# A change to a kernel

A Trainium2 kernel in Tile for eight cores. Each change is traced through the code before it is run; then its result is given, and at the end why.

## The inputs

From the reference program:

~~~python
kernel_name = 'mk_seq_postln_d1_jaxref_r8_39c0b5'
~~~

The reference program's inputs, by name, type and shape, before any split over the cores:

~~~text
L0_attn_x: bfloat16 [1, 2048, 128]
L0_attn_W_dq: bfloat16 [64, 128]
L0_attn_W_uq: bfloat16 [128, 64]
L0_attn_W_dkv: bfloat16 [64, 128]
L0_attn_W_uk: bfloat16 [128, 64]
L0_attn_W_uv: bfloat16 [128, 64]
L0_attn_W_o: bfloat16 [128, 128]
L0_ffn_w_router: bfloat16 [128, 8]
L0_ffn_wi: bfloat16 [8, 128, 512]
L0_ffn_wo: bfloat16 [8, 512, 128]
~~~

## The kernel

This version passes the check below.

~~~python
from concourse import mybir
import concourse.bass as bass
F32 = mybir.dt.float32
BF = mybir.dt.bfloat16
F16 = mybir.dt.float16
I32 = mybir.dt.int32
U32 = mybir.dt.uint32
ALU = mybir.AluOpType
AF = mybir.ActivationFunctionType
AX = mybir.AxisListType
ET = mybir.EngineType
RG = [list(range(8))]
SCALE = 8.0 ** -0.5
EPS = 1e-5
CAP = 80.0
HEAD = 155.0
TOP = 212.0
def input_shard_spec():
    return {"L0_attn_W_o": (("core_a", "core_b", "hbm"), None)}
def exchange(tc, o, i, **k):
    with tc.collective(replica_groups=RG, shared_outs=[o], sems=1) as cc:
        (r,) = cc.sems
        inc = cc.remote_dma_broadcast_einops(o, i, remote_sem=r, **k)
        cc.wait_inc(r, inc, acquire=[o])
def kernel(tc, ins, outs):
    nc = tc.nc
    with tc.sbuf_pool(name="const", bufs=1) as cp, tc.sbuf_pool(name="work", bufs=1) as wp, \
            tc.psum_pool(name="ps", bufs=1) as ps:
        with tc.manual_schedule(engines={ET.PE, ET.Activation, ET.DVE}):
            body(tc, nc, ins, outs[0], cp, wp, ps)
def body(tc, nc, ins, out, cp, wp, ps):
    x = ins["L0_attn_x"]
    V_, A_, T_, G_ = nc.vector, nc.scalar, nc.tensor, nc.gpsimd
    def sb(shape, dt, name):
        return cp.tile(shape, dt, name=name)
    def tmp(shape, dt, name, bufs=2):
        return wp.tile(shape, dt, name=name, tag=name, bufs=bufs)
    cnt = [0]
    def bank(i):
        return ps.tile([128, 512], F32, name=f"bank{i}", tag=f"bank{i}", bufs=1, offset=2048 * i)
    def pair():
        i = cnt[0] % 3
        cnt[0] += 1
        return i
    def stile():
        i = pair()
        return ps.tile([128, 2, 512], F32, name=f"pair{i}", tag=f"pair{i}", bufs=1, offset=4096 * i)
    def stwo():
        i = pair()
        return bank(2 * i), bank(2 * i + 1)
    def mtile():
        return bank(7)
    iop = sb([128, 1], I32, "iop")
    ioc = sb([128, 128], F32, "ioc")
    wuq = sb([128, 64], BF, "wuq")
    wuk = sb([128, 64], BF, "wuk")
    wuv = sb([128, 64], BF, "wuv")
    wdq = sb([64, 128], BF, "wdq")
    wdkv = sb([64, 128], BF, "wdkv")
    wo_s = sb([16, 128], BF, "wo_s")
    xt = sb([128, 2, 8, 128], BF, "xt")
    warm = sb([128, 128], BF, "warm")
    A_.preload_act_table_set("natural_log_exp_and_others")
    nc.sync.dma_start(out=wuq[:], in_=ins["L0_attn_W_uq"][:, :])
    nc.sync.dma_start(out=wuk[:], in_=ins["L0_attn_W_uk"][:, :])
    nc.sync.dma_start(out=wdq[:], in_=ins["L0_attn_W_dq"][:, :])
    nc.sync.dma_start(out=wdkv[:], in_=ins["L0_attn_W_dkv"][:, :])
    for hf in range(2):
        nc.sync.dma_start(out=xt[:, hf], in_=x[0, 1024 * hf:1024 * hf + 1024, :].rearrange("(p j) c -> p j c", j=8))
    V_.memset(warm[:], 0.5)
    G_.iota(iop[:], [[0, 1]], base=0, channel_multiplier=1)
    G_.iota(ioc[:], [[1, 128]], base=0, channel_multiplier=0, allow_small_or_imprecise_dtypes=True)
    G_.dma_start(out=wo_s[:], in_=ins["L0_attn_W_o"][:, :])
    G_.dma_start(out=wuv[:], in_=ins["L0_attn_W_uv"][:, :])
    pid_v = V_.partition_id()
    pid_g = G_.partition_id()
    pid_s = nc.sync.partition_id()
    iopf = sb([128, 1], F32, "iopf")
    V_.tensor_copy(iopf[:], iop[:])
    idf = sb([128, 128], F32, "idf")
    V_.tensor_scalar(idf[:], ioc[:], iopf[:, 0:1], None, ALU.is_equal)
    idb = sb([128, 128], BF, "idb")
    V_.tensor_copy(idb[:], idf[:])
    PH = sb([128, 4, 32], F16, "PH")
    PL = sb([128, 4, 32], F16, "PL")
    G_.memset(PH[:], 0.0)
    G_.memset(PL[:], 0.0)
    wdqs = sb([64, 16], F32, "wdqs")
    G_.tensor_copy(wdqs[:], wdq[:, bass.ds(pid_g * 16, 16)])
    wdkv32 = sb([64, 128], F32, "wdkv32")
    G_.tensor_copy(wdkv32[:], wdkv[:])
    CP = sb([128, 4, 4, 128], F16, "CP")
    G_.memset(CP[:, 1], 0.0)
    V = sb([128, 16, 2, 17], F32, "V")
    VB = sb([128, 16, 2, 17], BF, "VB")
    G_.memset(V[:, :, :, 8:16], 0.0)
    G_.memset(V[:, :, :, 16:17], 1.0)
    G_.memset(VB[:, :, :, 16:17], 1.0)
    qmi = sb([128, 1], I32, "qmi")
    V_.tensor_single_scalar(qmi[:], iop[:], 31, ALU.bitwise_and)
    qm = sb([128, 1], F32, "qm")
    V_.tensor_copy(qm[:], qmi[:])
    row0 = sb([128, 1], F32, "row0")
    t0 = sb([128, 1], F32, "t0")
    t1 = sb([128, 1], F32, "t1")
    mnk = sb([128, 1], F32, "mnk")
    mnq = sb([128, 1], F32, "mnq")
    idh = sb([128, 128], F16, "idh")
    hkm = sb([128, 2, 128], F16, "hkm")
    hm = sb([128, 2], F32, "hm")
    hbi = sb([128, 1], I32, "hbi")
    hb = sb([128, 1], F32, "hb")
    WSC = bank(6)
    def keep_warm(n, cols=512, dst=None):
        for _ in range(n):
            T_.matmul((WSC if dst is None else dst)[:, 0:cols], warm[:],
                      warm[:].unsqueeze(1).to_broadcast([128, cols // 128, 128]), start=True, stop=True)
    keep_warm(5)
    keep_warm(1, 128)
    m = mtile()
    T_.matmul(m[0:64, 0:128], wuq[:], idb[:], start=True, stop=True)
    T_.matmul(m[0:64, 128:192], wuq[:], wuk[:], start=True, stop=True)
    keep_warm(2)
    U = sb([64, 64], F32, "U")
    V_.tensor_copy(U[:], m[0:64, 128:192])
    uqs = sb([64, 16], BF, "uqs")
    V_.tensor_copy(uqs[:], m[0:64, bass.ds(pid_v * 16, 16)])
    V_.tensor_single_scalar(row0[:], qm[:], 0.0, ALU.is_equal)
    V_.tensor_single_scalar(t0[:], qm[:], 9.0, ALU.is_ge)
    V_.tensor_single_scalar(t1[:], qm[:], 17.0, ALU.is_ge)
    V_.tensor_single_scalar(hbi[:], iop[:], 5, ALU.logical_shift_right)
    V_.tensor_single_scalar(mnq[:], t1[:], -1.0, ALU.mult)
    V_.tensor_sub(mnk[:], t1[:], t0[:])
    V_.tensor_copy(hb[:], hbi[:])
    w = mtile()
    T_.matmul(w[0:64, 64:80], U[:], wdqs[:], start=True, stop=True)
    T_.matmul(w[:, 0:16], wdq[:], uqs[:], start=True, stop=True)
    keep_warm(1)
    kv = sb([64, 16], F32, "kv")
    V_.tensor_copy(kv[:], w[0:64, 64:80])
    V_.tensor_add(mnk[:], mnk[:], row0[:])
    for h in range(2):
        V_.tensor_single_scalar(hm[:, h:h + 1], hb[:], float(h), ALU.is_equal)
    V_.tensor_copy(idh[:], idf[:])
    T_.matmul(w[:, 16:32], wdkv32[:], kv[:], start=True, stop=True)
    w4 = w[:, 0:32].rearrange("p (g d) -> p g d", g=4).unsqueeze(2).to_broadcast([128, 4, 3, 8])
    PH4 = PH[:, :, 1:25].rearrange("p g (a d) -> p g a d", a=3)
    PL4 = PL[:, :, 1:25].rearrange("p g (a d) -> p g a d", a=3)
    V_.tensor_copy(PH4, w4)
    V_.tensor_tensor(PL4, w4, PH4, ALU.subtract)
    xT = sb([128, 2048], BF, "xT")
    def transpose_x(g, dst):
        hf, lo = g // 2, 64 * (g % 2)
        sv = dst.rearrange("c (p j) -> c j p", j=8)
        for j in range(8):
            T_.matmul(sv[:, j, :], xt[lo:lo + 64, hf, j, :], idb[lo:lo + 64, lo:lo + 64], start=True, stop=True)
    QA = sb([128, 2048], F16, "QA")
    KA = sb([128, 2048], F16, "KA")
    WT = {0: PH, 1: PL}
    def project(dst, qk, G):
        cols = slice(512 * G, 512 * G + 512)
        for n in range(2):
            for par in range(2):
                T_.matmul(dst[64 * par:64 * par + 64, :],
                          WT[n][:, 2 * qk:2 * qk + 2, :].rearrange("p h c -> p (h c)"), xT[:, cols],
                          start=n == 0, stop=n == 1)
    kxs = []
    def norm_a(blocks, nv):
        nb = len(blocks)
        for n_, blk in enumerate(blocks):
            T_.matmul(nv[:, 32 * n_:32 * n_ + 32], xT[:, 128 * blk:128 * blk + 128], PH[:, :, 1:9],
                      start=True, stop=True)
        sq = tmp([128, 8, 32], F32, "sq")
        return sq, nb
    def norm_b(sq, nb):
        n2 = tmp([128, 4, nb], F32, f"n2{nb}")
        V_.reduce_sum(n2[:].rearrange("p g b -> p b g"), sq[:, 0:nb].rearrange("p b (g d) -> p b g d", g=4), axis=AX.X)
        return n2
    def norm_c(n2, nb, nv):
        T_.matmul(nv[0:2 * nb, 256:384], n2[:, 2:4, :].rearrange("p h b -> p (h b)"), idf[:], start=True, stop=True)
        km = tmp([16, 1], F32, "km")
        V_.reduce_max(km[0:2 * nb], nv[0:2 * nb, 256:384], axis=AX.X)
        return km
    def norm_d(km, nb, nv):
        T_.matmul(nv[:, 384:384 + 2 * nb], km[0:2 * nb, 0:1].to_broadcast([2 * nb, 128]), idf[0:2 * nb, 0:2 * nb],
                  start=True, stop=True)
        kx = sb([128, 2], F32, f"kx{len(kxs)}")
        V_.reduce_max(kx[:], nv[:, 384:384 + 2 * nb].rearrange("p (h b) -> p h b", h=2), axis=AX.X)
        if kxs:
            V_.tensor_tensor(kx[:], kx[:], kxs[-1][:], ALU.max)
        kxs.append(kx)
    def norm_e(n2, nb):
        b9 = tmp([128, 8, 2], F32, "b9")
        V_.scalar_tensor_tensor(b9[:, 0:nb], n2[:, 0:2, :].rearrange("p h b -> p b h"), 9.05,
                                kxs[-1][:].unsqueeze(1).to_broadcast([128, nb, 2]), ALU.mult, ALU.mult)
        bi = tmp([128, 8, 2], I32, "bi")
        V_.tensor_single_scalar(bi[:, 0:nb], b9[:, 0:nb].bitcast(I32), 1, ALU.logical_shift_right)
        bs = tmp([128, 8, 2], I32, "bs")
        V_.tensor_single_scalar(bs[:, 0:nb], bi[:, 0:nb], 0x1FC00000, ALU.add)
        return bs
    def sample(G, hq, dst):
        for i in range(1 if G == 0 else 0, 4):
            T_.matmul(dst[:, 128 * i:128 * i + 128], hq[:, 128 * i:128 * i + 128], hkm[:, :, 0:64],
                      start=True, stop=True)
    def sample0(hq, dst):
        T_.matmul(dst[:, 0:256], hq[:, 0:128], hkm[:].rearrange("p h k -> p (h k)"), start=True, stop=True)
        for h in range(2):
            T_.matmul(dst[:, 128 * h:128 * h + 128], idb[:], negm[:], start=False, stop=True, skip_group_check=True)
    def ref_max(cm, dst, i0):
        V_.reduce_max(cm[:, i0:4].rearrange("p i h -> p (i h)"),
                      dst[:, 128 * i0:512].rearrange("p (i h k) -> p (i h) k", i=4 - i0, h=2), axis=AX.X)
    def ref_place(G, cm, bs, b0):
        i0 = 1 if G == 0 else 0
        cr = tmp([128, 4, 2], F32, "cr")
        V_.scalar_tensor_tensor(cr[:, i0:4], bs[:].bitcast(F32)[:, b0 + i0:b0 + 4, :], -3 * (TOP + HEAD), cm[:, i0:4],
                                ALU.add, ALU.max)
        if i0:
            V_.tensor_copy(cr[:, 0, :], cm[:, 0, :])
        V_.tensor_scalar(CP[:, G].rearrange("p i (a h z) -> p i a h z", a=2, h=2)[:, :, :, :, 0],
                         cr[:].unsqueeze(2).to_broadcast([128, 4, 2, 2]), -1.0 / 3, -HEAD, ALU.mult, ALU.add)
    def place_ref(G, dst):
        for i in range(4):
            T_.matmul(dst[:, 128 * i:128 * i + 128], CP[:, G, i, :], idh[:], start=False, stop=True,
                      skip_group_check=True)
    def low(dst, hi, mn, src):
        V_.scalar_tensor_tensor(dst, hi, mn[:, 0:1], src, ALU.mult, ALU.add)
    def hik(dst, src, act):
        if act:
            A_.activation(dst, src, AF.Identity, bias=row0[:, 0:1])
        else:
            V_.tensor_scalar(dst, src, row0[:, 0:1], None, ALU.add)
    def hiq(dst, src, act):
        if act:
            A_.activation(dst, src, AF.Copy)
        else:
            V_.tensor_copy(dst, src)
    def qc(G):
        return slice(512 * G, 512 * G + 512)
    WVh = sb([128, 16], F16, "WVh")
    WVl = sb([128, 16], F16, "WVl")
    woT = sb([128, 16], BF, "woT")
    kvv = sb([64, 16], F32, "kvv")
    def value_weights_a(m):
        T_.matmul(m[:, 0:16], wo_s[:], idb[0:16, 0:16], start=True, stop=True)
        A_.activation(woT[:], m[:, 0:16], AF.Copy)
    def value_weights_b(m):
        T_.matmul(m[0:64, 16:32], wuv[:], woT[:], start=True, stop=True)
        A_.activation(kvv[:], m[0:64, 16:32], AF.Copy)
    def value_weights_c(m):
        T_.matmul(m[:, 32:48], wdkv32[:], kvv[:], start=True, stop=True)
        A_.activation(WVh[:], m[:, 32:48], AF.Copy)
        V_.tensor_tensor(WVl[:], m[:, 32:48], WVh[:], ALU.subtract)
    negm = sb([128, 128], BF, "negm")
    negT = sb([128, 128], BF, "negT")
    hk0 = sb([128, 512], F16, "hk0")
    hk1 = sb([128, 512], F16, "hk1")
    hq0 = sb([128, 512], F16, "hq0")
    hq1 = sb([128, 512], F16, "hq1")
    hk2 = sb([128, 512], F16, "hk2")
    hq2 = sb([128, 512], F16, "hq2")
    bk0, bq1, bx0, bx1, bx2, bx3 = bank(0), bank(1), bank(2), bank(3), bank(4), bank(5)
    bw = mtile()
    nv = WSC
    transpose_x(0, bx0[:])
    transpose_x(1, bx1[:])
    value_weights_a(bw)
    A_.activation(xT[:, 0:512], bx0[:], AF.Copy)
    V_.tensor_copy(xT[:, 512:1024], bx1[:])
    project(bk0[:], 1, 0)
    sq, nb = norm_a(range(8), nv)
    A_.activation(sq[:].rearrange("p b c -> p (b c)"), nv[:, 0:256], AF.Square)
    n2 = norm_b(sq, 8)
    project(bq1[:], 0, 1)
    transpose_x(2, bx2[:])
    for h in range(2):
        A_.activation(hkm[:, h, :], bk0[:, 0:128], AF.Copy, scale=hm[:, h:h + 1])
    hik(hk0[:], bk0[:], True)
    hiq(hq1[:], bq1[:], False)
    transpose_x(3, bx3[:])
    km = norm_c(n2, 8, nv)
    A_.activation(xT[:, 1024:1536], bx2[:], AF.Copy)
    bk1 = bank(2)
    project(bk1[:], 1, 1)
    ms = mtile()
    sample(1, hq1, ms[:])
    norm_d(km, 8, nv)
    A_.activation(xT[:, 1536:2048], bx3[:], AF.Copy)
    hik(hk1[:], bk1[:], True)
    cm1 = tmp([128, 4, 2], F32, "cm")
    ref_max(cm1, ms, 0)
    bs = norm_e(n2, 8)
    ref_place(1, cm1, bs, 4)
    b0_, bk2, b2_ = bank(3), bank(4), bank(5)
    project(b0_[:], 0, 0)
    hiq(hq0[:], b0_[:], True)
    project(bk2[:], 1, 2)
    hik(hk2[:], bk2[:], True)
    low(KA[:, qc(0)], hk0[:], mnk, bk0[:])
    place_ref(1, bq1[:])
    low(QA[:, qc(1)], hq1[:], mnq, bq1[:])
    low(KA[:, qc(1)], hk1[:], mnk, bk1[:])
    project(b2_[:], 0, 2)
    hiq(hq2[:], b2_[:], True)
    bw = mtile()
    value_weights_b(bw)
    value_weights_c(bw)
    sel = sb([128, 18], F32, "sel")
    mT = sb([128, 128], F32, "mT")
    W15 = sb([128, 15, 128], BF, "W15")
    Wp = sb([128, 8, 128], BF, "Wp")
    onesb = sb([128, 128], BF, "onesb")
    epst = sb([128, 1], F32, "epst")
    wr = sb([128, 8], BF, "wr")
    wr32 = sb([128, 8], F32, "wr32")
    wrc = sb([128, 8], F32, "wrc")
    cen = sb([128, 128], F32, "cen")
    xo = sb([128, 2, 128], BF, "xo")
    wi = sb([128, 8, 512], BF, "wi")
    wo = sb([128, 8, 4, 128], BF, "wo")
    nc.sync.dma_start(out=xo[:], in_=x[0, :, :].rearrange("(T p r) c -> p T r c", T=2, r=8)[:, :, bass.ds(pid_s, 1), :])
    nc.sync.dma_start(out=wr[:], in_=ins["L0_ffn_w_router"][:, :])
    for hh in range(2):
        nc.sync.dma_start(out=wi[:, 4 * hh:4 * hh + 4, :],
                          in_=ins["L0_ffn_wi"][4 * hh:4 * hh + 4].rearrange("e h f -> h e f"))
        nc.sync.dma_start(out=wo[:, 4 * hh:4 * hh + 4, :, :],
                          in_=ins["L0_ffn_wo"][4 * hh:4 * hh + 4].rearrange("e (p f) h -> p e f h", f=4))
    G_.memset(CP[:, 0], 0.0)
    G_.tensor_scalar(negm[:], ioc[:], iopf[:, 0:1], -1e30, ALU.is_gt, ALU.mult)
    G_.tensor_scalar(negT[:], ioc[:], iopf[:, 0:1], -1e30, ALU.is_lt, ALU.mult)
    G_.tensor_scalar(mT[:], ioc[:], iopf[:, 0:1], None, ALU.is_ge)
    G_.memset(CP[:, 2:4], 0.0)
    G_.memset(epst[:], EPS)
    strict = sb([128, 128], BF, "strict")
    G_.tensor_scalar(strict[:], ioc[:], iopf[:, 0:1], None, ALU.is_gt)
    G_.tensor_copy(W15[:, 0:8, :], strict[:].unsqueeze(1).to_broadcast([128, 8, 128]))
    incl = sb([128, 128], BF, "incl")
    G_.tensor_copy(incl[:], mT[:])
    G_.tensor_copy(W15[:, 8:15, :], incl[:].unsqueeze(1).to_broadcast([128, 7, 128]))
    G_.tensor_copy(Wp[:].rearrange("p s q -> p (s q)"),
                   W15[:].rearrange("p s q -> p (s q)")[:, bass.ds(pid_g * 128, 1024)])
    G_.memset(onesb[:], 1.0)
    G_.tensor_copy(wr32[:], wr[:])
    G_.tensor_single_scalar(cen[:], idf[:], 1.0 / 128, ALU.subtract)
    tgt = sb([128, 1], F32, "tgt")
    def consts():
        V_.tensor_scalar(hbi[:], iop[:], 5, 1, ALU.logical_shift_right, ALU.bitwise_and)
        V_.tensor_copy(hb[:], hbi[:])
        V_.tensor_single_scalar(tgt[:], qm[:], 8.0, ALU.is_ge)
        V_.scalar_tensor_tensor(qm[:], tgt[:], -8.0, qm[:], ALU.mult, ALU.add)
        V_.scalar_tensor_tensor(tgt[:], hb[:], 9.0, qm[:], ALU.mult, ALU.add)
        V_.scalar_tensor_tensor(tgt[:], t1[:], -100.0, tgt[:], ALU.mult, ALU.add)
        V_.tensor_scalar(sel[:], ioc[:, 0:18], tgt[:, 0:1], None, ALU.is_equal)
    def router_const():
        m = mtile()
        T_.matmul(m[:, 0:8], cen[:], wr32[:], start=True, stop=True)
        V_.tensor_copy(wrc[:], m[:, 0:8])
    def values(b0, nb, m=None):
        m = mtile() if m is None else m
        for n_ in range(nb):
            blk = b0 + n_
            for n, W_ in enumerate((WVh, WVl)):
                T_.matmul(m[:, 16 * n_:16 * n_ + 16], xT[:, 128 * blk:128 * blk + 128], W_[:], start=n == 0, stop=n == 1)
        V_.tensor_copy(V[:, b0:b0 + nb, :, 0:8], m[:, 0:16 * nb].rearrange("p (b h d) -> p b h d", b=nb, h=2))
        G_.tensor_copy(VB[:, b0:b0 + nb, :, 0:8], V[:, b0:b0 + nb, :, 0:8])
        G_.tensor_tensor(VB[:, b0:b0 + nb, :, 8:16], V[:, b0:b0 + nb, :, 0:8], VB[:, b0:b0 + nb, :, 0:8], ALU.subtract)
    st = {}
    def late_q1(G):
        m = mtile()
        hq_ = tmp([128, 512], F16, "hql", 2)
        project(m[:], 0, G)
        hiq(hq_[:], m[:], False)
        st["hq%d" % G] = hq_
    def late_q2(G):
        m = mtile()
        project(m[:], 0, G)
        place_ref(G, m[:])
        low(QA[:, qc(G)], st["hq%d" % G][:], mnq, m[:])
    def late_k(G):
        m = mtile()
        hk_ = tmp([128, 512], F16, "hkl", 1)
        project(m[:], 1, G)
        hik(hk_[:], m[:], False)
        low(KA[:, qc(G)], hk_[:], mnk, m[:])
    def late_sample(G, bs_, b0):
        cm = tmp([128, 4, 2], F32, "cm")
        m = mtile()
        sample(G, st["hq%d" % G], m[:])
        ref_max(cm, m, 1 if G == 0 else 0)
        if G == 0:
            st["cm0"] = cm
        else:
            ref_place(G, cm, st["bs"] if bs_ is None else bs_, b0)
    def group0_sample0():
        m = mtile()
        sample0(st["hq0"], m)
        cm = st["cm0"]
        V_.reduce_max(cm[:, 0, :], m[:, 0:256].rearrange("p (h k) -> p h k", h=2), axis=AX.X)
        ref_place(0, cm, bs, 0)
    def keys12():
        low(KA[:, qc(2)], hk2[:], mnk, bk2[:])
    def late_norm_a():
        m = WSC
        sq, nb = norm_a(range(8, 16), m[:])
        nqk = tmp([128, 256], F32, "nqk")
        V_.tensor_copy(nqk[:], m[:, 0:256])
        G_.tensor_tensor(sq[:].rearrange("p b c -> p (b c)"), nqk[:], nqk[:], ALU.mult)
        st["sq2"] = sq
    def late_norm_c():
        st["n2"] = norm_b(st["sq2"], 8)
        st["km"] = norm_c(st["n2"], 8, WSC)
    def late_norm_d():
        norm_d(st["km"], 8, WSC)
        st["bs"] = norm_e(st["n2"], 8)
        st["yt"] = WSC
    def units(G):
        full = [[[(j, 0, 512, 0)], [(j + 1, 0, 512, 0)]] for j in range(0, 4 * G, 2)]
        return full + [[[(4 * G, 0, 512, 0)], [(4 * G + 1, 128, 384, 0)]],
                       [[(4 * G + 2, 256, 256, 0), (4 * G + 3, 384, 128, 256)]]]
    def scores(G, unit):
        ts = [stile() for _ in unit]
        for t, tile_ in zip(ts, unit):
            for (j, off, wdt, col) in tile_:
                for h in range(2):
                    r = 32 * (2 * (j % 2) * (len(tile_) == 1) + h)
                    T_.matmul(t[:, h, col:col + wdt], KA[r:r + 32, 128 * j:128 * j + 128],
                              QA[r:r + 32, 512 * G + off:512 * G + off + wdt], start=True, stop=True)
                if j == 0 and G == 0:
                    for h in range(2):
                        T_.matmul(t[:, h, 0:128], idb[:], negT[:], start=False, stop=True, skip_group_check=True)
        Ps = []
        for t, tile_ in zip(ts, unit):
            wtot = sum(c[2] for c in tile_)
            P = tmp([128, 2, 512], F32, "P", 9)
            A_.activation(P[:, :, 0:wtot], t[:, :, 0:wtot], AF.Exp, scale=SCALE)
            Ps.append(P)
        return Ps
    def mask(G, unit, Ps, last):
        for P, tile_ in zip(Ps, unit):
            for (j, off, wdt, col) in tile_:
                if j >= 4 * G and j > 0:
                    (V_ if last else G_).tensor_tensor(P[:, :, col:col + 128], P[:, :, col:col + 128],
                                                       mT[:].unsqueeze(1).to_broadcast([128, 2, 128]), ALU.mult)
    def halves(Ps):
        out_ = []
        for n_, P in enumerate(Ps):
            Lo = tmp([128, 2, 512], BF, "Lo", 6)
            (G_, V_)[n_].tensor_tensor(Lo[:], P[:], P[:].bitcast(BF)[:, :, 1::2], ALU.subtract)
            out_.append(Lo)
        return out_
    def pv(G, unit, Ps, Ls):
        yt = st["yt"]
        if Ls is None:
            for P, tile_ in zip(Ps, unit):
                for (j, off, wdt, col) in tile_:
                    for h in range(2):
                        r = 32 * (2 * (j % 2) + h)
                        T_.matmul(yt[r:r + 17, off:off + wdt], V[:, j, h, :], P[:, h, col:col + wdt],
                                  start=j < 2, stop=j >= 4 * G + 2)
            return
        for n_ in range(2):
            for P, Lo, tile_ in zip(Ps, Ls, unit):
                (j, off, wdt, col), = tile_
                for h in range(2):
                    r = 32 * (2 * (j % 2) + h)
                    src = Lo[:, h, :] if n_ else P[:].bitcast(BF)[:, h, 1::2]
                    T_.matmul(yt[r:r + 17, :], VB[:, j, h, :], src, start=j < 2 and n_ == 0, stop=False)
    Y = sb([128, 2, 8, 16], F32, "Y")
    def finish_a(G, last):
        ysb = tmp([128, 512], F32, "ysb")
        yt = st["yt"]
        if last:
            A_.activation(ysb[:], yt[:], AF.Copy)
        else:
            V_.tensor_copy(ysb[:], yt[:])
        if G == 1:
            V_.memset(yt[64:128, 0:128], 0.0)
        st["ysb"] = ysb
    def finish_b(G):
        b = G % 2
        ysb = st["ysb"]
        m = mtile()
        mv = m[:, 0:144].rearrange("p (s c) -> p s c", s=8)
        yv = ysb[:].rearrange("p (t s) -> p s t", s=8)
        for a in range(2):
            for S in range(8):
                p0 = 64 * b + 32 * a
                T_.matmul(mv[p0:p0 + 32, S, :], yv[:, S, 32 * a:32 * a + 32], sel[:], start=True, stop=True)
        rng = slice(64 * b, 64 * b + 64)
        mvh = mv[rng].rearrange("p s (h c) -> p s h c", h=2)
        rec = tmp([128, 8, 2], F32, "rec")
        V_.reciprocal(rec[rng], mvh[:, :, :, 8])
        yn = tmp([128, 8, 16], F32, "yn")
        V_.tensor_tensor(yn[rng].rearrange("p s (h d) -> p s h d", h=2), mvh[:, :, :, 0:8],
                         rec[rng].unsqueeze(3).to_broadcast([64, 8, 2, 8]), ALU.mult)
        exchange(tc, Y[rng, G // 2], yn[rng], rearrange="R p S c -> S p R c")
    def ln_stats(z, name):
        s6 = tmp([128, 6], F32, name + "s")
        V_.bn_stats(s6[:], z)
        mv = tmp([128, 2], F32, name + "m")
        V_.bn_aggr(mv[:], s6[:])
        lnv = tmp([128, 1], F32, name + "l")
        A_.activation(lnv[:], mv[:, 1:2], AF.Ln, bias=epst[:, 0:1])
        r = tmp([128, 1], F32, name + "r")
        A_.activation(r[:], lnv[:], AF.Exp, scale=-0.5)
        return mv, r
    def ln_apply(dst, z, mv, r):
        V_.tensor_scalar(dst, z, mv[:, 0:1], r[:, 0:1], ALU.subtract, ALU.mult)
    x1 = sb([128, 2, 128], F32, "x1")
    OUT = sb([128, 2, 128], BF, "OUT")
    ALLO = sb([128, 2, 8, 128], BF, "ALLO")
    mo = [dict(), dict()]
    def moe_z(T):
        z = tmp([128, 128], F32, "z")
        V_.tensor_add(z[:], Y[:, T].rearrange("p r c -> p (r c)"), xo[:, T, :])
        m = mtile()
        T_.matmul(m[:, 0:128], z[:], idf[:], start=True, stop=True)
        mo[T].update(z=z, zm=m)
    def moe_zT(T):
        zT = tmp([128, 128], F32, "zT")
        V_.tensor_copy(zT[:], mo[T]["zm"][:, 0:128])
        m = mtile()
        T_.matmul(m[:, 0:8], zT[:], wrc[:], start=True, stop=True)
        mo[T]["lgs"] = m
    def moe_route(T):
        lg = mo[T]["lgs"]
        mx = tmp([128, 8], F32, "mx")
        ix = tmp([128, 8], U32, "ix")
        V_.max_with_indices(mx[:], ix[:], lg[:, 0:8])
        ixf = tmp([128, 2], F32, "ixf")
        V_.tensor_copy(ixf[:], ix[:, 0:2])
        mk = tmp([128, 2, 8], BF, "mk")
        V_.tensor_tensor(mk[:], ioc[:, 0:8].unsqueeze(1).to_broadcast([128, 2, 8]),
                         ixf[:].unsqueeze(2).to_broadcast([128, 2, 8]), ALU.is_equal)
        MA = tmp([128, 8, 16], BF, "MA")
        exchange(tc, MA[:], mk[:].rearrange("p k e -> p (k e)"), repeat="R p c -> S p R c")
        mo[T]["lnm"], mo[T]["lnr"] = ln_stats(mo[T]["z"][:], "ln1")
        ln_apply(x1[:, T, :], mo[T]["z"][:], mo[T]["lnm"], mo[T]["lnr"])
        m = mtile()
        T_.matmul(m[:, 0:128], x1[:, T, :], idf[:], start=True, stop=True)
        xTb = tmp([128, 128], BF, "xTb")
        if T == 1:
            A_.activation(xTb[:], m[:, 0:128], AF.Copy)
        else:
            V_.tensor_copy(xTb[:], m[:, 0:128])
        mo[T].update(MA=MA, mk=mk, mx=mx, xTb=xTb)
    def moe_gates(T):
        mx, mk, r = mo[T]["mx"], mo[T]["mk"], mo[T]["lnr"]
        nmx = tmp([128, 1], F32, "nmx")
        V_.tensor_scalar(nmx[:], mx[:, 0:1], r[:, 0:1], -1.0, ALU.mult, ALU.mult)
        ex = tmp([128, 8], F32, "ex")
        sm = tmp([128, 1], F32, "sm")
        A_.activation(ex[:], mx[:], AF.Exp, bias=nmx[:, 0:1], scale=r[:, 0:1], accum_out=sm[:])
        rs = tmp([128, 1], F32, "rs")
        V_.reciprocal(rs[:], sm[:])
        gt = tmp([128, 2], F32, "gt")
        V_.tensor_scalar(gt[:], ex[:, 0:2], rs[:, 0:1], None, ALU.mult)
        gm = tmp([128, 2, 8], F32, "gm")
        V_.tensor_tensor(gm[:], mk[:], gt[:].unsqueeze(2).to_broadcast([128, 2, 8]), ALU.mult)
        mo[T]["gm"] = gm
    def moe_pos(T):
        MA, gm = mo[T]["MA"], mo[T]["gm"]
        pos = mtile()
        for k in range(8):
            T_.matmul(pos[:, 0:16], Wp[:, k, :], MA[:, 7 - k, :], start=k == 0, stop=False)
        for k in range(8):
            T_.matmul(pos[:, 8:16], onesb[:], MA[:, k, 0:8], start=False, stop=k == 7)
        cb2 = tmp([128, 16], F32, "cb2")
        V_.scalar_tensor_tensor(cb2[:], pos[:, 0:16], CAP, gm[:].rearrange("p k e -> p (k e)"), ALU.is_lt, ALU.mult)
        cb = tmp([128, 8], F32, "cb")
        V_.tensor_add(cb[:], cb2[:, 0:8], cb2[:, 8:16])
        mo[T]["cb"] = cb
    def ffn_in(T, e, hp, act):
        for f in range(4):
            T_.matmul(hp[:, 128 * f:128 * f + 128], wi[:, e, f::4], mo[T]["xTb"][:], start=True, stop=True)
        hT = tmp([128, 512], BF, "hT", 6)
        if act:
            A_.activation(hT[:], hp, AF.Relu)
        else:
            V_.tensor_relu(hT[:], hp)
        mo[T]["h%d" % e] = hT
    def ffn_out(T, e, o):
        hT = mo[T]["h%d" % e]
        for f in range(4):
            T_.matmul(o, hT[:, 128 * f:128 * f + 128], wo[:, e, f, :], start=f == 0, stop=f == 3)
    def combine(T, e, o):
        if e == 0:
            mo[T]["acc"] = tmp([128, 128], F32, "acc")
        acc = mo[T]["acc"]
        V_.scalar_tensor_tensor(acc[:], o, mo[T]["cb"][:, e:e + 1], x1[:, T, :] if e == 0 else acc[:], ALU.mult, ALU.add)
    def moe_end(T):
        acc = mo[T]["acc"]
        mv, r = ln_stats(acc[:], "ln2")
        ln_apply(OUT[:, T, :], acc[:], mv, r)
        exchange(tc, ALLO[:, T], OUT[:, T, :], repeat="R p c -> S p R c")
        nc.sync.dma_start(out=out[0, 1024 * T:1024 * T + 1024, :].rearrange("(p r) c -> p (r c)", r=8),
                          in_=ALLO[:, T].rearrange("p r c -> p (r c)"))
    def ffn0_in(e):
        m = mtile()
        ffn_in(0, e, m[:], False)
    def ffn0_out(*es):
        m = mtile()
        for n_, e in enumerate(es):
            ffn_out(0, e, m[:, 128 * n_:128 * n_ + 128])
        for n_, e in enumerate(es):
            combine(0, e, m[:, 128 * n_:128 * n_ + 128])
    def L(f, *a):
        return lambda: f(*a)
    steps = [(G, u) for G in (1, 0, 2, 3) for u in units(G)]
    st["hq0"], st["hq2"] = hq0, hq2
    fills = {
        0: ([late_norm_a, keys12, L(values, 0, 8)], [L(late_sample, 0, bs, 0)]),
        1: ([late_norm_c, group0_sample0], [late_norm_d]),
        2: ([L(late_q2, 0)], [L(late_sample, 2, None, 0)]),
        3: ([L(late_q2, 2)], [L(values, 8, 8), consts]),
        4: ([router_const], [L(late_q1, 3)]),
        5: ([L(late_k, 3)], []),
        6: ([L(finish_b, 1)], [L(late_sample, 3, None, 4)]),
        7: ([L(late_q2, 3)], []),
        8: ([L(finish_b, 0)], []),
        10: ([L(moe_z, 0)], [L(moe_zT, 0)]),
        11: ([L(moe_route, 0)], [L(moe_gates, 0)]),
        12: ([L(ffn0_in, 0)], [L(ffn0_in, 1)]),
        13: ([L(moe_pos, 0)], [L(ffn0_out, 0, 1)]),
        14: ([L(finish_b, 2)], [L(ffn0_in, 2)]),
        15: ([L(ffn0_in, 3)], [L(ffn0_out, 2, 3)]),
        16: ([L(ffn0_in, 4)], [L(ffn0_in, 5)]),
        17: ([L(ffn0_out, 4, 5)], [L(ffn0_in, 6)]),
        18: ([L(ffn0_in, 7)], [L(ffn0_out, 6, 7)]),
    }
    N = len(steps)
    split = {1, 7, 9, 13, 15, 17}
    Pq, Lq = {}, {}
    nxt = 0
    for k in range(N + 2):
        if k < N:
            Pq[k] = scores(*steps[k])
        if 0 < k <= N:
            p = k - 1
            mask(*steps[p], Pq[p], p >= N - 2)
            Lq[p] = halves(Pq[p]) if p in split else None
        for f in fills.get(k, ([], []))[0]:
            f()
        while nxt < N and nxt + (3 if nxt in split else 2) <= k:
            G, u = steps[nxt]
            pv(G, u, Pq.pop(nxt), Lq.pop(nxt))
            nxt += 1
            if nxt == N or steps[nxt][0] != G:
                finish_a(G, nxt == N)
        for f in fills.get(k, ([], []))[1]:
            f()
    finish_b(3)
    moe_end(0)
    keep_warm(5, dst=st["yt"])
    moe_z(1)
    keep_warm(1, dst=st["yt"])
    moe_zT(1)
    keep_warm(4, dst=st["yt"])
    moe_route(1)
    moe_gates(1)
    Oa, Ob = stwo()
    hp = [b_[:] for b_ in stwo() + stwo()]
    def o1(e):
        return (Oa if e < 4 else Ob)[:, 128 * (e % 4):128 * (e % 4) + 128]
    for e in range(4):
        ffn_in(1, e, hp[e], e % 2 == 0)
    ffn_out(1, 0, o1(0))
    ffn_out(1, 1, o1(1))
    ffn_in(1, 4, hp[0], True)
    ffn_in(1, 5, hp[1], False)
    moe_pos(1)
    ffn_out(1, 2, o1(2))
    ffn_out(1, 3, o1(3))
    ffn_in(1, 6, hp[2], True)
    ffn_in(1, 7, hp[3], False)
    for e in range(4, 8):
        ffn_out(1, e, o1(e))
    cb = mo[1]["cb"]
    tt = sb([128, 5, 128], F32, "tt")
    t0_ = tmp([128, 128], F32, "t0_")
    for e in range(4):
        A_.activation(t0_[:] if e == 0 else tt[:, e - 1, :], o1(e), AF.Copy, scale=cb[:, e:e + 1])
    V_.scalar_tensor_tensor(tt[:, 3, :], o1(4), cb[:, 4:5], x1[:, 1, :], ALU.mult, ALU.add)
    V_.scalar_tensor_tensor(tt[:, 4, :], o1(5), cb[:, 5:6], t0_[:], ALU.mult, ALU.add)
    V_.scalar_tensor_tensor(tt[:, 3, :], o1(6), cb[:, 6:7], tt[:, 3, :], ALU.mult, ALU.add)
    V_.scalar_tensor_tensor(tt[:, 4, :], o1(7), cb[:, 7:8], tt[:, 4, :], ALU.mult, ALU.add)
    acc = tmp([128, 128], F32, "acc")
    V_.reduce_sum(acc[:], tt[:].rearrange("p e c -> p c e"), axis=AX.X)
    mo[1]["acc"] = acc
    moe_end(1)
~~~

## The check

Each version is built for the chip and then run in the instruction-level simulator with its race detector on. The run must end, and the outputs must be finite and agree with the reference within bounds. A version can fail by a data race, a semaphore race, a deadlock, NaN or inf, wrong values, a read of memory that it has not written, or a refusal by the build. The simulator fills memory that was never written with NaN and refuses most reads of bytes that still belong to an earlier tile. Tile gives a tile its slot at its first write; tiles of one tag take their slots in the order in which the code first writes them, while other ready work may be reordered; a deadlock over slots is found when the kernel is built.

## Change 1, to the kernel above

~~~diff
--- before.py
+++ after.py
@@ -90,7 +90,7 @@
     wdkv32 = sb([64, 128], F32, "wdkv32")
     G_.tensor_copy(wdkv32[:], wdkv[:])
     CP = sb([128, 4, 4, 128], F16, "CP")
-    G_.memset(CP[:, 1], 0.0)
+    G_.memset(CP[:, 2], 0.0)
     V = sb([128, 16, 2, 17], F32, "V")
     VB = sb([128, 16, 2, 17], BF, "VB")
     G_.memset(V[:, :, :, 8:16], 0.0)
@@ -166,37 +166,34 @@
                           start=n == 0, stop=n == 1)
     kxs = []
     def norm_a(blocks, nv):
-        nb = len(blocks)
         for n_, blk in enumerate(blocks):
             T_.matmul(nv[:, 32 * n_:32 * n_ + 32], xT[:, 128 * blk:128 * blk + 128], PH[:, :, 1:9],
                       start=True, stop=True)
-        sq = tmp([128, 8, 32], F32, "sq")
-        return sq, nb
     def norm_b(sq, nb):
-        n2 = tmp([128, 4, nb], F32, f"n2{nb}")
-        V_.reduce_sum(n2[:].rearrange("p g b -> p b g"), sq[:, 0:nb].rearrange("p b (g d) -> p b g d", g=4), axis=AX.X)
+        n2 = sb([128, 4, nb], F32, f"n2{nb}")
+        V_.reduce_sum(n2[:].rearrange("p g b -> p b g"), sq[:].rearrange("p (b g d) -> p b g d", b=nb, g=4), axis=AX.X)
         return n2
     def norm_c(n2, nb, nv):
-        T_.matmul(nv[0:2 * nb, 256:384], n2[:, 2:4, :].rearrange("p h b -> p (h b)"), idf[:], start=True, stop=True)
-        km = tmp([16, 1], F32, "km")
-        V_.reduce_max(km[0:2 * nb], nv[0:2 * nb, 256:384], axis=AX.X)
+        T_.matmul(nv[0:2 * nb, 384:512], n2[:, 2:4, :].rearrange("p h b -> p (h b)"), idf[:], start=True, stop=True)
+        km = tmp([24, 1], F32, "km")
+        V_.reduce_max(km[0:2 * nb], nv[0:2 * nb, 384:512], axis=AX.X)
         return km
     def norm_d(km, nb, nv):
-        T_.matmul(nv[:, 384:384 + 2 * nb], km[0:2 * nb, 0:1].to_broadcast([2 * nb, 128]), idf[0:2 * nb, 0:2 * nb],
+        T_.matmul(nv[:, 0:2 * nb], km[0:2 * nb, 0:1].to_broadcast([2 * nb, 128]), idf[0:2 * nb, 0:2 * nb],
                   start=True, stop=True)
         kx = sb([128, 2], F32, f"kx{len(kxs)}")
-        V_.reduce_max(kx[:], nv[:, 384:384 + 2 * nb].rearrange("p (h b) -> p h b", h=2), axis=AX.X)
+        V_.reduce_max(kx[:], nv[:, 0:2 * nb].rearrange("p (h b) -> p h b", h=2), axis=AX.X)
         if kxs:
             V_.tensor_tensor(kx[:], kx[:], kxs[-1][:], ALU.max)
         kxs.append(kx)
     def norm_e(n2, nb):
-        b9 = tmp([128, 8, 2], F32, "b9")
+        b9 = tmp([128, 12, 2], F32, "b9")
         V_.scalar_tensor_tensor(b9[:, 0:nb], n2[:, 0:2, :].rearrange("p h b -> p b h"), 9.05,
                                 kxs[-1][:].unsqueeze(1).to_broadcast([128, nb, 2]), ALU.mult, ALU.mult)
-        bi = tmp([128, 8, 2], I32, "bi")
+        bi = tmp([128, 12, 2], I32, "bi")
         V_.tensor_single_scalar(bi[:, 0:nb], b9[:, 0:nb].bitcast(I32), 1, ALU.logical_shift_right)
-        bs = tmp([128, 8, 2], I32, "bs")
-        V_.tensor_single_scalar(bs[:, 0:nb], bi[:, 0:nb], 0x1FC00000, ALU.add)
+        bs = sb([128, nb, 2], I32, f"bs{nb}")
+        V_.tensor_single_scalar(bs[:], bi[:, 0:nb], 0x1FC00000, ALU.add)
         return bs
     def sample(G, hq, dst):
         for i in range(1 if G == 0 else 0, 4):
@@ -254,55 +251,46 @@
     negT = sb([128, 128], BF, "negT")
     hk0 = sb([128, 512], F16, "hk0")
     hk1 = sb([128, 512], F16, "hk1")
-    hq0 = sb([128, 512], F16, "hq0")
-    hq1 = sb([128, 512], F16, "hq1")
-    hk2 = sb([128, 512], F16, "hk2")
     hq2 = sb([128, 512], F16, "hq2")
-    bk0, bq1, bx0, bx1, bx2, bx3 = bank(0), bank(1), bank(2), bank(3), bank(4), bank(5)
-    bw = mtile()
+    bk0, bq2, bx0, bx1, bx2, bx3 = bank(0), bank(1), bank(2), bank(3), bank(4), bank(5)
     nv = WSC
     transpose_x(0, bx0[:])
+    A_.activation(xT[:, 0:512], bx0[:], AF.Copy)
+    transpose_x(2, bx2[:])
+    V_.tensor_copy(xT[:, 1024:1536], bx2[:])
     transpose_x(1, bx1[:])
-    value_weights_a(bw)
-    A_.activation(xT[:, 0:512], bx0[:], AF.Copy)
-    V_.tensor_copy(xT[:, 512:1024], bx1[:])
+    A_.activation(xT[:, 512:1024], bx1[:], AF.Copy)
+    transpose_x(3, bx3[:])
     project(bk0[:], 1, 0)
-    sq, nb = norm_a(range(8), nv)
-    A_.activation(sq[:].rearrange("p b c -> p (b c)"), nv[:, 0:256], AF.Square)
-    n2 = norm_b(sq, 8)
-    project(bq1[:], 0, 1)
-    transpose_x(2, bx2[:])
     for h in range(2):
         A_.activation(hkm[:, h, :], bk0[:, 0:128], AF.Copy, scale=hm[:, h:h + 1])
+    project(bq2[:], 0, 2)
+    hiq(hq2[:], bq2[:], False)
+    norm_a(range(12), nv)
+    sq = sb([128, 384], F32, "sq12")
+    A_.activation(sq[:], nv[:, 0:384], AF.Square)
+    n2 = norm_b(sq, 12)
     hik(hk0[:], bk0[:], True)
-    hiq(hq1[:], bq1[:], False)
-    transpose_x(3, bx3[:])
-    km = norm_c(n2, 8, nv)
-    A_.activation(xT[:, 1024:1536], bx2[:], AF.Copy)
+    ms = mtile()
+    sample(2, hq2, ms[:])
+    km = norm_c(n2, 12, nv)
+    cm2 = tmp([128, 4, 2], F32, "cm")
+    ref_max(cm2, ms, 0)
     bk1 = bank(2)
     project(bk1[:], 1, 1)
-    ms = mtile()
-    sample(1, hq1, ms[:])
-    norm_d(km, 8, nv)
+    norm_d(km, 12, nv)
+    bs = norm_e(n2, 12)
     A_.activation(xT[:, 1536:2048], bx3[:], AF.Copy)
     hik(hk1[:], bk1[:], True)
-    cm1 = tmp([128, 4, 2], F32, "cm")
-    ref_max(cm1, ms, 0)
-    bs = norm_e(n2, 8)
-    ref_place(1, cm1, bs, 4)
-    b0_, bk2, b2_ = bank(3), bank(4), bank(5)
-    project(b0_[:], 0, 0)
-    hiq(hq0[:], b0_[:], True)
-    project(bk2[:], 1, 2)
-    hik(hk2[:], bk2[:], True)
+    ref_place(2, cm2, bs, 8)
+    bw = mtile()
+    value_weights_a(bw)
+    value_weights_b(bw)
+    keep_warm(1, dst=bank(4))
     low(KA[:, qc(0)], hk0[:], mnk, bk0[:])
-    place_ref(1, bq1[:])
-    low(QA[:, qc(1)], hq1[:], mnq, bq1[:])
+    place_ref(2, bq2[:])
+    low(QA[:, qc(2)], hq2[:], mnq, bq2[:])
     low(KA[:, qc(1)], hk1[:], mnk, bk1[:])
-    project(b2_[:], 0, 2)
-    hiq(hq2[:], b2_[:], True)
-    bw = mtile()
-    value_weights_b(bw)
     value_weights_c(bw)
     sel = sb([128, 18], F32, "sel")
     mT = sb([128, 128], F32, "mT")
@@ -324,11 +312,11 @@
                           in_=ins["L0_ffn_wi"][4 * hh:4 * hh + 4].rearrange("e h f -> h e f"))
         nc.sync.dma_start(out=wo[:, 4 * hh:4 * hh + 4, :, :],
                           in_=ins["L0_ffn_wo"][4 * hh:4 * hh + 4].rearrange("e (p f) h -> p e f h", f=4))
-    G_.memset(CP[:, 0], 0.0)
+    G_.memset(CP[:, 0:2], 0.0)
     G_.tensor_scalar(negm[:], ioc[:], iopf[:, 0:1], -1e30, ALU.is_gt, ALU.mult)
     G_.tensor_scalar(negT[:], ioc[:], iopf[:, 0:1], -1e30, ALU.is_lt, ALU.mult)
     G_.tensor_scalar(mT[:], ioc[:], iopf[:, 0:1], None, ALU.is_ge)
-    G_.memset(CP[:, 2:4], 0.0)
+    G_.memset(CP[:, 3], 0.0)
     G_.memset(epst[:], EPS)
     strict = sb([128, 128], BF, "strict")
     G_.tensor_scalar(strict[:], ioc[:], iopf[:, 0:1], None, ALU.is_gt)
@@ -364,24 +352,29 @@
         G_.tensor_copy(VB[:, b0:b0 + nb, :, 0:8], V[:, b0:b0 + nb, :, 0:8])
         G_.tensor_tensor(VB[:, b0:b0 + nb, :, 8:16], V[:, b0:b0 + nb, :, 0:8], VB[:, b0:b0 + nb, :, 0:8], ALU.subtract)
     st = {}
-    def late_q1(G):
-        m = mtile()
-        hq_ = tmp([128, 512], F16, "hql", 2)
+    def late_q(G):
+        m = mtile()
         project(m[:], 0, G)
-        hiq(hq_[:], m[:], False)
-        st["hq%d" % G] = hq_
-    def late_q2(G):
-        m = mtile()
-        project(m[:], 0, G)
-        place_ref(G, m[:])
-        low(QA[:, qc(G)], st["hq%d" % G][:], mnq, m[:])
+        q32 = tmp([128, 512], F32, "q32")
+        V_.tensor_copy(q32[:], m[:])
+        hq_ = tmp([128, 512], F16, "hql")
+        G_.tensor_copy(hq_[:], q32[:])
+        G_.tensor_tensor(QA[:, qc(G)], hq_[:], mnq[:, 0:1].to_broadcast([128, 512]), ALU.mult)
+        qp = sb([128, 512], F16, f"qp{G}")
+        G_.tensor_tensor(qp[:], QA[:, qc(G)], q32[:], ALU.add)
+        st["hq%d" % G], st["qp%d" % G] = hq_, qp
+    def late_place(G):
+        m = mtile()
+        for i in range(4):
+            T_.matmul(m[:, 128 * i:128 * i + 128], CP[:, G, i, :], idh[:], start=True, stop=True)
+        V_.tensor_tensor(QA[:, qc(G)], m[:], st["qp%d" % G][:], ALU.add)
     def late_k(G):
         m = mtile()
         hk_ = tmp([128, 512], F16, "hkl", 1)
         project(m[:], 1, G)
         hik(hk_[:], m[:], False)
         low(KA[:, qc(G)], hk_[:], mnk, m[:])
-    def late_sample(G, bs_, b0):
+    def late_sample(G, b0):
         cm = tmp([128, 4, 2], F32, "cm")
         m = mtile()
         sample(G, st["hq%d" % G], m[:])
@@ -389,29 +382,28 @@
         if G == 0:
             st["cm0"] = cm
         else:
-            ref_place(G, cm, st["bs"] if bs_ is None else bs_, b0)
+            ref_place(G, cm, st["bs3"] if G == 3 else bs, b0)
     def group0_sample0():
         m = mtile()
         sample0(st["hq0"], m)
         cm = st["cm0"]
         V_.reduce_max(cm[:, 0, :], m[:, 0:256].rearrange("p (h k) -> p h k", h=2), axis=AX.X)
         ref_place(0, cm, bs, 0)
-    def keys12():
-        low(KA[:, qc(2)], hk2[:], mnk, bk2[:])
-    def late_norm_a():
-        m = WSC
-        sq, nb = norm_a(range(8, 16), m[:])
-        nqk = tmp([128, 256], F32, "nqk")
-        V_.tensor_copy(nqk[:], m[:, 0:256])
-        G_.tensor_tensor(sq[:].rearrange("p b c -> p (b c)"), nqk[:], nqk[:], ALU.mult)
-        st["sq2"] = sq
-    def late_norm_c():
-        st["n2"] = norm_b(st["sq2"], 8)
-        st["km"] = norm_c(st["n2"], 8, WSC)
-    def late_norm_d():
-        norm_d(st["km"], 8, WSC)
-        st["bs"] = norm_e(st["n2"], 8)
-        st["yt"] = WSC
+    def norm3_a():
+        m = mtile()
+        norm_a(range(12, 16), m[:])
+        nqk = tmp([128, 128], F32, "nqk")
+        V_.tensor_copy(nqk[:], m[:, 0:128])
+        sq = sb([128, 128], F32, "sq4")
+        G_.tensor_tensor(sq[:], nqk[:], nqk[:], ALU.mult)
+        st["sq3"] = sq
+    def norm3_c():
+        st["n3"] = norm_b(st["sq3"], 4)
+        st["km"] = norm_c(st["n3"], 4, mtile())
+    def norm3_d():
+        norm_d(st["km"], 4, mtile())
+        st["bs3"] = norm_e(st["n3"], 4)
+    st["yt"] = WSC
     def units(G):
         full = [[[(j, 0, 512, 0)], [(j + 1, 0, 512, 0)]] for j in range(0, 4 * G, 2)]
         return full + [[[(4 * G, 0, 512, 0)], [(4 * G + 1, 128, 384, 0)]],
@@ -440,11 +432,11 @@
                 if j >= 4 * G and j > 0:
                     (V_ if last else G_).tensor_tensor(P[:, :, col:col + 128], P[:, :, col:col + 128],
                                                        mT[:].unsqueeze(1).to_broadcast([128, 2, 128]), ALU.mult)
-    def halves(Ps):
+    def halves(p, Ps):
         out_ = []
         for n_, P in enumerate(Ps):
             Lo = tmp([128, 2, 512], BF, "Lo", 6)
-            (G_, V_)[n_].tensor_tensor(Lo[:], P[:], P[:].bitcast(BF)[:, :, 1::2], ALU.subtract)
+            (V_ if n_ or p >= 12 else G_).tensor_tensor(Lo[:], P[:], P[:].bitcast(BF)[:, :, 1::2], ALU.subtract)
             out_.append(Lo)
         return out_
     def pv(G, unit, Ps, Ls):
@@ -512,13 +504,13 @@
     def moe_z(T):
         z = tmp([128, 128], F32, "z")
         V_.tensor_add(z[:], Y[:, T].rearrange("p r c -> p (r c)"), xo[:, T, :])
-        m = mtile()
+        m = bank((7, 0)[T])
         T_.matmul(m[:, 0:128], z[:], idf[:], start=True, stop=True)
         mo[T].update(z=z, zm=m)
     def moe_zT(T):
         zT = tmp([128, 128], F32, "zT")
         V_.tensor_copy(zT[:], mo[T]["zm"][:, 0:128])
-        m = mtile()
+        m = bank((7, 1)[T])
         T_.matmul(m[:, 0:8], zT[:], wrc[:], start=True, stop=True)
         mo[T]["lgs"] = m
     def moe_route(T):
@@ -535,7 +527,7 @@
         exchange(tc, MA[:], mk[:].rearrange("p k e -> p (k e)"), repeat="R p c -> S p R c")
         mo[T]["lnm"], mo[T]["lnr"] = ln_stats(mo[T]["z"][:], "ln1")
         ln_apply(x1[:, T, :], mo[T]["z"][:], mo[T]["lnm"], mo[T]["lnr"])
-        m = mtile()
+        m = bank((7, 2)[T])
         T_.matmul(m[:, 0:128], x1[:, T, :], idf[:], start=True, stop=True)
         xTb = tmp([128, 128], BF, "xTb")
         if T == 1:
@@ -572,7 +564,7 @@
     def ffn_in(T, e, hp, act):
         for f in range(4):
             T_.matmul(hp[:, 128 * f:128 * f + 128], wi[:, e, f::4], mo[T]["xTb"][:], start=True, stop=True)
-        hT = tmp([128, 512], BF, "hT", 6)
+        hT = tmp([128, 512], BF, "hT%d" % T, 6)
         if act:
             A_.activation(hT[:], hp, AF.Relu)
         else:
@@ -605,30 +597,29 @@
             combine(0, e, m[:, 128 * n_:128 * n_ + 128])
     def L(f, *a):
         return lambda: f(*a)
-    steps = [(G, u) for G in (1, 0, 2, 3) for u in units(G)]
-    st["hq0"], st["hq2"] = hq0, hq2
+    steps = [(G, u) for G in (2, 1, 0, 3) for u in units(G)]
     fills = {
-        0: ([late_norm_a, keys12, L(values, 0, 8)], [L(late_sample, 0, bs, 0)]),
-        1: ([late_norm_c, group0_sample0], [late_norm_d]),
-        2: ([L(late_q2, 0)], [L(late_sample, 2, None, 0)]),
-        3: ([L(late_q2, 2)], [L(values, 8, 8), consts]),
-        4: ([router_const], [L(late_q1, 3)]),
-        5: ([L(late_k, 3)], []),
-        6: ([L(finish_b, 1)], [L(late_sample, 3, None, 4)]),
-        7: ([L(late_q2, 3)], []),
-        8: ([L(finish_b, 0)], []),
-        10: ([L(moe_z, 0)], [L(moe_zT, 0)]),
-        11: ([L(moe_route, 0)], [L(moe_gates, 0)]),
-        12: ([L(ffn0_in, 0)], [L(ffn0_in, 1)]),
-        13: ([L(moe_pos, 0)], [L(ffn0_out, 0, 1)]),
-        14: ([L(finish_b, 2)], [L(ffn0_in, 2)]),
-        15: ([L(ffn0_in, 3)], [L(ffn0_out, 2, 3)]),
-        16: ([L(ffn0_in, 4)], [L(ffn0_in, 5)]),
-        17: ([L(ffn0_out, 4, 5)], [L(ffn0_in, 6)]),
-        18: ([L(ffn0_in, 7)], [L(ffn0_out, 6, 7)]),
+        0: ([L(values, 0, 8)], [L(late_k, 2)]),
+        1: ([L(late_q, 1)], []),
+        2: ([L(late_sample, 1, 4)], [L(late_q, 0)]),
+        3: ([L(late_place, 1)], [L(late_sample, 0, 0)]),
+        4: ([group0_sample0], [L(values, 8, 8)]),
+        5: ([L(late_place, 0)], [L(late_q, 3)]),
+        6: ([norm3_a], [consts]),
+        7: ([norm3_c], [norm3_d]),
+        8: ([L(finish_b, 2)], [L(late_sample, 3, 0)]),
+        9: ([L(late_place, 3)], [L(late_k, 3)]),
+        10: ([router_const], []),
+        12: ([L(finish_b, 1)], []),
+        14: ([L(finish_b, 0)], []),
+        16: ([L(moe_z, 0)], [L(moe_zT, 0)]),
+        17: ([L(moe_route, 0)], [L(moe_gates, 0)]),
+        18: ([L(ffn0_in, 0)], [L(ffn0_in, 1)]),
+        19: ([L(moe_pos, 0)], [L(ffn0_out, 0, 1)]),
+        20: ([L(ffn0_in, 2)], [L(ffn0_in, 3)]),
     }
     N = len(steps)
-    split = {1, 7, 9, 13, 15, 17}
+    split = {1, 3, 7, 12, 14}
     Pq, Lq = {}, {}
     nxt = 0
     for k in range(N + 2):
@@ -637,7 +628,7 @@
         if 0 < k <= N:
             p = k - 1
             mask(*steps[p], Pq[p], p >= N - 2)
-            Lq[p] = halves(Pq[p]) if p in split else None
+            Lq[p] = halves(p, Pq[p]) if p in split else None
         for f in fills.get(k, ([], []))[0]:
             f()
         while nxt < N and nxt + (3 if nxt in split else 2) <= k:
@@ -649,16 +640,20 @@
         for f in fills.get(k, ([], []))[1]:
             f()
     finish_b(3)
+    ffn0_out(2, 3)
+    ffn0_in(4)
+    ffn0_in(5)
+    moe_z(1)
+    ffn0_out(4, 5)
+    moe_zT(1)
+    ffn0_in(6)
+    moe_route(1)
+    ffn0_in(7)
+    moe_gates(1)
+    ffn0_out(6, 7)
     moe_end(0)
-    keep_warm(5, dst=st["yt"])
-    moe_z(1)
-    keep_warm(1, dst=st["yt"])
-    moe_zT(1)
-    keep_warm(4, dst=st["yt"])
-    moe_route(1)
-    moe_gates(1)
-    Oa, Ob = stwo()
-    hp = [b_[:] for b_ in stwo() + stwo()]
+    Oa, Ob = bank(4), bank(5)
+    hp = [bank(i)[:] for i in range(4)]
     def o1(e):
         return (Oa if e < 4 else Ob)[:, 128 * (e % 4):128 * (e % 4) + 128]
     for e in range(4):
~~~

### Trace

1. Hunks in order.
 - `CP[:, 2]` is cleared early instead of `CP[:, 1]`; `CP[:, 0:2]` and `CP[:, 3]` are cleared later.
 - The norm helpers take 12 or 4 blocks. The transposed norms move to columns 384:512, the broadcast maxima to 0:2nb, and `n2`, `bs`, `sq` become const tiles.
 - The preamble prepares query group 2 instead of 1. `hq0`, `hq1`, `hk2` go, and a `keep_warm` into bank 4 is added.
 - `late_q`/`late_place` replace `late_q1`/`late_q2`, with tags `q32`, `hql` and tiles `qp0`, `qp1`, `qp3`.
 - `norm3_a/c/d` work in bank 7, and `st["yt"] = WSC` is set at once.
 - `halves` takes `p`. T=1 of `moe_z/zT/route` uses banks 0, 1, 2. Tag `hT` splits into `hT0`, `hT1`.
 - Group order becomes 2, 1, 0, 3, with new `fills` and `split` and a new tail on banks 0-5.

2. Preamble reads of `xT`. `norm_a(range(12), nv)` reads columns 0:1536. These are written by `A_.activation(xT[:, 0:512]...)`, `V_.tensor_copy(xT[:, 1024:1536]...)` and `A_.activation(xT[:, 512:1024]...)`, all ahead of it. `project(bq2[:], 0, 2)` reads 1024:1536. Columns 1536:2048 come from bx3 (bank 5) before the loop. All of `xT` has a writer.

3. Does 12-block norm work fit bank 6? Twelve blocks of 32 give columns 0:384, and `norm_c` uses 384:512, ending exactly at 512 fp32. `norm_c` has M=24, so `km` is [24,1]; `norm_d` has K=24 and writes columns 0:24. That overwrite follows the Square read through sq, n2, the norm_c matmul and km, a data chain. A start flag clears bits and not data, as the Trainium skill's PSUM page states, so columns 0:384 survive `norm_c`. Shapes agree: sq is 384 = 12·4·8, and n2 is [128,4,12].

4. Reference bounds. `ref_place(2, cm2, bs, 8)` reads bs 8:12 of 12; group 1 reads 4:8, group 0 reads 1:4, and group 3 reads 0:4 of the four-block `bs4`. Group 2's causal keys are blocks 0-11, all in the first `kx`; group 3 takes the maximum of `kx1` with `kx0`. Groups 0 and 1 now use a looser key bound than the 8-block one. Does that lower their exponents? Only if bound minus 3·367 beats the sampled `cm`. Group 2 previously used a bound over 16 blocks, looser still, so this is the same kind of slack; its effect depends on values not printed.

5. PSUM accumulation in bank 1: `project` starts two 64-partition halves, `hiq(hq2...)` reads, and `place_ref(2, bq2[:])` adds without start. No other matmul touches bank 1 between, so the bits remain set. CP group 2 is wholly cleared before `ref_place`. This accumulates correctly.

6. Bank 7 in the preamble: w, then `ms` (read by `ref_max`), then `bw`, used for value weights a, b, c at columns 0:16, 16:32, 32:48. Each later matmul needs the previous ScalarE result, so PE and ScalarE alternate. The extra tile in bank 4 follows the read of bx2 and has no reader; its slot frees after its write.

7. `late_q` arithmetic. QA temporarily holds mnq·hq, which is −hq in rows 17 and up and zero elsewhere, exact in F16. `qp` = that + q32. `late_place` builds the reference with start=True, nonzero only in row 0 of each 32, where PH column 0 makes q zero. So m + qp equals the former `low` result, with the same F16 rounding. GpSimd touches only q32, hq_, QA, qp and mnq, all in SBUF; the VectorE add has one PSUM input, within the PSUM page's limit of one tensor input. Operands are legal.

8. Key and query readiness. Group lengths are 6, 4, 2, 8, so N = 20: steps 0-5 are G2, 6-9 G1, 10-11 G0, 12-19 G3. Steps 0-3 need KA blocks 0-7, from the preamble; steps 4-5 need blocks 8-11, from `late_k(2)` at k=0. QA(1) arrives at k=3 for step 6, QA(0) at k=5 for step 10, QA(3) at k=9 for step 12, and KA(3) at k=9 for steps 18-19. `hq1` is made at k=1 and sampled at k=2; `hq0` at k=2, sampled at k=3 and 4; `hq3` at k=5, sampled at 8, with `bs3` made at 7. No name is read before it is set.

9. Values: `values(0,8)` runs at k=0, first pv at k=2. `values(8,8)` runs at k=4; step 4 (blocks 8, 9) is consumed at k=6. Split steps 1, 3, 7, 12, 14 are (2,3), (6,7), (2,3), (0,1), (4,5) of their groups, each full width off the diagonal, so the single-tuple unpacking holds. Step 12 has j<2 and starts at n_=0.

10. Yt and ysb. finish_a(2) falls at k=7 and finish_b(2) at 8; finish_a(1) at 11, finish_b(1) at 12; finish_a(0) at 13, finish_b(0) at 14; finish_a(3) at 21, finish_b(3) after the loop. `st["ysb"]` is never overwritten early. Does G0 still find zeros for block 1 in columns 0:128? `if G == 1:` clears rows 64:128, and G0 still directly follows G1. The unused rows of bank 6 hold the five full-width `keep_warm` results, so the full copy is finite.

11. Slots. P: at scores k, at most steps k−3..k are live, 8 of 9. Lo: at most 4 of 6. `hql` third use is at k=5, after hq1's sample at 2. `hkl` is freed at k=0 before k=9. hT1: e6 and e7 reuse the slots of e0 and e1, whose `ffn_out` comes earlier. Bank 7 tiles are each read out before the next write. Added SBUF is several KiB against a rough total near 145 KiB of about 208, so there is ample room.

12. Tail. For T=1, zm in bank 0 is read by `moe_zT` while the interleaved T=0 work uses bank 7; lgs sits in bank 1, the transpose in bank 2. hp tiles in banks 0-3 are written later. `moe_pos(0)` at k=19 precedes every T=0 combine. h4 to h7 exist before their `ffn0_out`. Y[:,0] is complete after finish_b at 12 and 14, before `moe_z` at 16; Y[:,1] after finish_b(3). Exchanges keep their count, and every core issues the same program, so moving the T=1 mask exchange ahead of ALLO[:,0] matches on all cores. The removed `keep_warm` calls wrote data nobody read.

13. No fault was found. The riskiest new access is the two-stage write of `QA[:, qc(G)]` by GpSimd and then VectorE; it is closed by the dependency through `qp` in `V_.tensor_tensor(QA[:, qc(G)], m[:], st["qp%d" % G][:], ALU.add)`. The remaining doubt is the looser bound for groups 0 and 1 and overlap handling for pair and bank tiles. The forecast is a pass.

Verdict before the run: it passes the check (chance of passing: 85 in 100).

### Result

The version passed the check.

## Why change 1 passed

A near version deadlocked:

~~~text
concourse.bass_interp.DeadlockException: Deadlock detected!
Tile bank7_1122 (needed by I-1123, InstMatmult from kernel.py::576) is waiting for a slot of tag 'bank7' (without tag= or offset=, a tile's tag is its name) of pool 'ps' (bufs=1); all of that tag's slots are held by bank7_1120.
If the tiles on a line above must be live at the same time, raise bufs= for their tag or give some of them another tag.
If tiles on the same bytes must be live at the same time, give one of them other bytes, for example with offset= or a larger ring window.
[cut]
~~~

From that version to this one:

~~~diff
--- before.py
+++ after.py
@@ -505,5 +505,5 @@
         z = tmp([128, 128], F32, "z")
         V_.tensor_add(z[:], Y[:, T].rearrange("p r c -> p (r c)"), xo[:, T, :])
-        m = mtile()
+        m = bank((7, 0)[T])
         T_.matmul(m[:, 0:128], z[:], idf[:], start=True, stop=True)
         mo[T].update(z=z, zm=m)
@@ -511,5 +511,5 @@
         zT = tmp([128, 128], F32, "zT")
         V_.tensor_copy(zT[:], mo[T]["zm"][:, 0:128])
-        m = mtile()
+        m = bank((7, 1)[T])
         T_.matmul(m[:, 0:8], zT[:], wrc[:], start=True, stop=True)
         mo[T]["lgs"] = m
@@ -528,5 +528,5 @@
         mo[T]["lnm"], mo[T]["lnr"] = ln_stats(mo[T]["z"][:], "ln1")
         ln_apply(x1[:, T, :], mo[T]["z"][:], mo[T]["lnm"], mo[T]["lnr"])
-        m = mtile()
+        m = bank((7, 2)[T])
         T_.matmul(m[:, 0:128], x1[:, T, :], idf[:], start=True, stop=True)
         xTb = tmp([128, 128], BF, "xTb")
@@ -565,5 +565,5 @@
         for f in range(4):
             T_.matmul(hp[:, 128 * f:128 * f + 128], wi[:, e, f::4], mo[T]["xTb"][:], start=True, stop=True)
-        hT = tmp([128, 512], BF, "hT", 6)
+        hT = tmp([128, 512], BF, "hT%d" % T, 6)
         if act:
             A_.activation(hT[:], hp, AF.Relu)
@@ -653,6 +653,6 @@
     ffn0_out(6, 7)
     moe_end(0)
-    Oa, Ob = stwo()
-    hp = [b_[:] for b_ in stwo() + stwo()]
+    Oa, Ob = bank(4), bank(5)
+    hp = [bank(i)[:] for i in range(4)]
     def o1(e):
         return (Oa if e < 4 else Ob)[:, 128 * (e % 4):128 * (e % 4) + 128]
~~~

The easiest place to break is the new tail, where T=0 expert work is interleaved with T=1 routing. `moe_z(1)` leaves a result in `zm`, which is read only by `V_.tensor_copy(zT[:], mo[T]["zm"][:, 0:128])` in `moe_zT(1)`; `ffn0_out(4, 5)` lies between and takes bank 7 through `mtile()`. `m = bank((7, 0)[T])` keeps the T=1 result in bank 0, so bank 7 is free for it.

In the near version `zm` was also bank 7, with `bufs=1`. The message shows a matmul, I-1123, waiting for a bank7 slot held by bank7_1120; counting from the hunk positions, it is the matmul of `ffn_out`. The code leaves only `zm` as the holder: the bank 7 tile written before each other `ffn0_out` is read out ahead of that call. VectorE is under `manual_schedule`, so its `combine` calls come before the `zT` copy: the combine needs the matmul, the matmul the slot, the slot the later copy. The one-slot rule comes from the message, the order from the code.

`lgs` has the same shape across `ffn0_in(6)`, whose relu precedes `V_.max_with_indices`; `bank((7, 1)[T])` closes it (that hunk alone: not run). The earlier passing kernel put only `keep_warm` on `st["yt"]`, bank 6, between these calls.

On a chip. No chip run of this version is shown, and a pass in the simulator leaves that open.

The trace in hindsight. Step 12 decided it: it places `zm` and `lgs` for T=1 in banks 0 and 1 "while the interleaved T=0 work uses bank 7". It did not spell out the cycle this avoids, and step 13 called the `QA` write the riskiest access instead.

Step 10 is false in "The unused rows of bank 6 hold the five full-width `keep_warm` results". Eight full-width calls target `WSC` (5 + 2 + 1), and `norm_a` then overwrites columns 0:384 on all 128 rows, so warm data can remain only in 384:512. The contents are still finite. Step 6 lists the bank 7 tiles of the preamble from `w` on and leaves out `m`, the tile before it, which changes nothing.

Step 11's total "near 145 KiB" is an estimate that no message states; the build accepted the space. The run settles, for the check's inputs, the looser bound of groups 0 and 1, and that the overlapping pair and bank tiles build and run.

To carry over. When work is interleaved between a PSUM tile's write and its delayed read, list every other user of that one-slot tag in between, and check whether the in-order engine that must do the read first has to finish work depending on such a user.
